# A change to a kernel

A Trainium2 kernel in Tile. Each change is traced through the code before it is run; then its result is given, and at the end why.

## The inputs

The reference program's inputs, by name, type and shape:

~~~text
x: float32 [4, 512, 512]
ctx_1024: float32 [4, 512, 256]
L0_attn_Wqkv_w: float32 [4096, 512]
L0_attn_Wqkv_b: float32 [4096]
L0_attn_lambda_q1: float32 [128]
L0_attn_lambda_k1: float32 [128]
L0_attn_lambda_q2: float32 [128]
L0_attn_lambda_k2: float32 [128]
L0_attn_subln_w: float32 [256]
L0_attn_out_w: float32 [512, 2048]
L0_attn_out_b: float32 [512]
L0_xattn_in_proj_w: float32 [512, 256]
L0_xattn_conv_w: float32 [512, 1, 4]
L0_xattn_conv_b: float32 [512]
L0_xattn_x_proj_w: float32 [48, 512]
L0_xattn_dt_proj_w: float32 [512, 16]
L0_xattn_dt_proj_b: float32 [512]
L0_xattn_A_log: float32 [512, 16]
L0_xattn_D: float32 [512]
L0_ffn_sw1: float32 [256, 512]
L0_ffn_swg: float32 [256, 512]
L0_ffn_sw2: float32 [512, 256]
L0_ffn_rw1: float32 [16, 256, 128]
L0_ffn_rwg: float32 [16, 256, 128]
L0_ffn_rw2: float32 [16, 128, 256]
L0_ffn_Wg: float32 [16, 512]
L0_ffn_Wdown: float32 [128, 512]
L0_ffn_Wup: float32 [512, 128]
L0_ffn_biases: float32 [16]
~~~

## The kernel

This version passes the check below. Lines that stand in the diff are not repeated here, as marked.

~~~python
import math
from contextlib import ExitStack
import concourse.bass as bass
import concourse.tile as tile
from concourse import mybir
from concourse.masks import make_causal_mask, make_identity
from concourse._compat import with_exitstack
F32 = mybir.dt.float32
AF = mybir.ActivationFunctionType
ALU = mybir.AluOpType
AX = mybir.AxisListType
PSUM = bass.MemoryType.PSUM
DRAM = bass.MemoryType.DRAM
P = 128
B, S, HID = 4, 512, 512
NT = S // P
NH, NG, HD = 8, 4, 128
LAMBDA_INIT = 0.8 - 0.6 * math.exp(-0.3 * 1)
EPS = 1e-5
CTX, DI, NST, DTR, KC = 256, 512, 16, 16, 4
# ... lines 21 to 34 stand in the diff
    tc: tile.TileContext,
    x, xT, ctxT,
    wqkvT, bqkv, bv, lam4, subln, owT, ob,
    inT, convw, convb, xpT, dtT, dtb, alog, dskip,
    sw1T, swgT, sw2T, rw1T, rwgT, rw2T, wgT, wdT, wuT, gbias,
    out,
):
    nc = tc.nc
# ... lines 43 to 50 stand in the diff
    make_identity(nc, ident)
    mhalf = const.tile([P, NT], F32, tag="mhalf", name="mhalf")
    nc.gpsimd.memset(mhalf, -0.5)
    one = const.tile([P, 1], F32, tag="one", name="one")
    nc.gpsimd.memset(one, 1.0)
# ... lines 56 to 343 stand in the diff
                nc.tensor.transpose(pt[:, i * P : (i + 1) * P], res[b][:, i, c * P : (c + 1) * P], ident)
            nc.scalar.copy(x2T[:, c, :], pt)
        pl = ps_m.tile([P, S], F32, tag="mm", name="ps_gate")
        for i in range(NT):
            for c in range(4):
                nc.tensor.matmul(
                    pl[:, i * NE : (i + 1) * NE], lhsT=x2T[:, c, i * P : (i + 1) * P], rhs=w_g[:, c, :],
                    start=(c == 0), stop=(c == 3),
                )
        pr = small.tile([P, NT, NE], F32, tag="pr", name="pr")
        nc.scalar.activation(pr.rearrange("p i e -> p (i e)"), pl[:, : NT * NE], AF.Sigmoid)
        sc = small.tile([P, NT, NE], F32, tag="sc", name="sc")
        nc.vector.tensor_tensor(sc, pr, gb.unsqueeze(1).to_broadcast([P, NT, NE]), ALU.add)
        m8 = small.tile([P, NT, 8], F32, tag="m8", name="m8")
        rp = small.tile([P, NT, NE], F32, tag="rp", name="rp")
        for i in range(NT):
            nc.vector.max(out=m8[:, i, :], in_=sc[:, i, :])
            nc.vector.match_replace(
                out=rp[:, i, :], in_to_replace=m8[:, i, :], in_values=sc[:, i, :], imm_value=-3e38
# ... lines 363 to 436 stand in the diff
        a = np.asarray(a).reshape(-1, P, *shape)
        return np.swapaxes(a, 0, 1)
    d = {
        "x": i["x"],
        "xT": np.swapaxes(i["x"], 1, 2),
        "ctxT": np.swapaxes(i["ctx_1024"], 1, 2),
        "wqkvT": i["L0_attn_Wqkv_w"].T,
        "bqkv": cols(i["L0_attn_Wqkv_b"]),
        "bv": i["L0_attn_Wqkv_b"][3072:],
        "lam4": np.concatenate([i[f"L0_attn_lambda_{n}"] for n in ("q1", "k1", "q2", "k2")]),
        "subln": cols(i["L0_attn_subln_w"]),
        "owT": i["L0_attn_out_w"].T,
        "ob": i["L0_attn_out_b"],
        "inT": i["L0_xattn_in_proj_w"].T,
        "convw": cols(i["L0_xattn_conv_w"], KC),
        "convb": cols(i["L0_xattn_conv_b"]),
        "xpT": i["L0_xattn_x_proj_w"].T,
        "dtT": i["L0_xattn_dt_proj_w"].T,
        "dtb": cols(i["L0_xattn_dt_proj_b"]),
        "alog": cols(i["L0_xattn_A_log"], NST),
        "dskip": cols(i["L0_xattn_D"]),
        "sw1T": i["L0_ffn_sw1"].T,
        "swgT": i["L0_ffn_swg"].T,
        "sw2T": i["L0_ffn_sw2"].T,
        "rw1T": i["L0_ffn_rw1"].transpose(2, 0, 1),
        "rwgT": i["L0_ffn_rwg"].transpose(2, 0, 1),
        "rw2T": i["L0_ffn_rw2"].reshape(NE, LAT, 2, P).transpose(3, 0, 2, 1),
        "wgT": i["L0_ffn_Wg"].T,
        "wdT": i["L0_ffn_Wdown"].T,
        "wuT": i["L0_ffn_Wup"].T,
        "gbias": i["L0_ffn_biases"],
    }
    return {k: np.ascontiguousarray(v) for k, v in d.items()}
def kernel(**inputs):
    import numpy as _np
    import concourse.bacc as _bacc
    from concourse.bass_utils import run_bass_kernel_spmd as _run
    nc = _bacc.Bacc("TRN2", target_bir_lowering=False, num_devices=1)
    arrays, args = {}, []
    for name, a in _layout({k: _np.asarray(v) for k, v in inputs.items()}).items():
        arrays[f"in_{name}_dram"] = a
        args.append(
            nc.dram_tensor(f"in_{name}_dram", a.shape, mybir.dt.from_np(a.dtype), kind="ExternalInput").ap()
        )
    args.append(nc.dram_tensor("out_0_dram", (B, S, HID), F32, kind="ExternalOutput").ap())
    with tile.TileContext(nc) as tc:
        decoder_kernel(tc, *args)
    r = _run(nc, [arrays], core_ids=[0])
    return r.results[0]["out_0_dram"]
~~~

## The check

Each version is built for the chip and then run in the instruction-level simulator with its race detector on. The run must end, and the outputs must be finite and agree with the reference within bounds. A version can fail by a data race, a semaphore race, a deadlock, NaN or inf, wrong values, a read of memory that it has not written, or a refusal by the build. The simulator fills memory that was never written with NaN and refuses most reads of bytes that still belong to an earlier tile. Tile gives a tile its slot at its first write; tiles of one tag take their slots in the order in which the code first writes them, while other ready work may be reordered; a deadlock over slots is found when the kernel is built. The race detector takes semaphore waits and drains, with what follows from them, as order. Queue order serves between TensorE's matmuls and transposes, except in the row-tile case below; on another engine it does not order a compute instruction's write after an earlier compute instruction's read, whatever the distance. It also counts as data races, when nothing orders them, two engines on one PSUM bank and 32-partition quadrant, reads included; two matmuls from different row tiles of one tiling mode into one bank and quadrant; and two Pool instructions in which different Q7 cores both read or both write the same 16 partitions, the cores being counted from each operand's start partition. A wait on an engine's compute instruction covers its earlier compute instructions. Most reads of SBUF or PSUM bytes last written under another tensor's name are refused, padding included.

## Change 1, to the kernel above

~~~diff
--- before.py
+++ after.py
@@ -21,14 +21,23 @@
 ND = DI // P
 LAT, FH, NE, SCALE = 128, 256, 16, 2.5
 NEG = -1e30
-def interleave(main, n_main, side, n_side):
-    done = 0
-    for k, _ in enumerate(main):
-        while done < n_side and done * n_main < (k + 1) * n_side:
+AHEAD = 1200
+PER_UNIT, PER_EXPERT = 54 / 160, 19 / 37
+def hurried(tc, steps, ahead):
+    while True:
+        with tc.high_priority(offset=ahead):
+            try:
+                next(steps)
+            except StopIteration:
+                return
+        yield
+def beside(main, side, per_main):
+    owed = 0.0
+    for _ in main:
+        owed += per_main
+        while owed >= 1:
             next(side, None)
-            done += 1
-    for _ in side:
-        pass
+            owed -= 1
 @with_exitstack
 def decoder_kernel(
     ctx: ExitStack,
@@ -43,8 +52,16 @@
     const = ctx.enter_context(tc.tile_pool(name="const", bufs=1))
     small = ctx.enter_context(tc.tile_pool(name="small", bufs=4))
     dram = ctx.enter_context(tc.tile_pool(name="scratch", bufs=1, space=DRAM))
-    def load(pool, shape, src, tag, bufs=None):
-        t = pool.tile(shape, F32, tag=tag, name=tag, bufs=bufs)
+    sp = ctx.enter_context(tc.tile_pool(name="scan", bufs=1))
+    wk_ = ctx.enter_context(tc.tile_pool(name="work", bufs=2))
+    wp = ctx.enter_context(tc.tile_pool(name="weights", bufs=1))
+    ps_s = ctx.enter_context(tc.tile_pool(name="ps_s", bufs=3, space=PSUM))
+    ps_t = ctx.enter_context(tc.tile_pool(name="ps_t", bufs=1, space=PSUM))
+    ps_o = ctx.enter_context(tc.tile_pool(name="ps_o", bufs=1, space=PSUM))
+    ps_m = ctx.enter_context(tc.tile_pool(name="ps_m", bufs=2, space=PSUM))
+    ps_x = ctx.enter_context(tc.tile_pool(name="ps_x", bufs=1, space=PSUM))
+    def load(pool, shape, src, tag, name=None, bufs=None):
+        t = pool.tile(shape, F32, tag=tag, name=name or tag, bufs=bufs)
         nc.sync.dma_start(out=t, in_=src)
         return t
     ident = const.tile([P, P], F32, tag="ident", name="ident")
@@ -56,288 +73,281 @@
     res = [const.tile([P, NT, HID], F32, tag=f"res{b}", name=f"res{b}") for b in range(B)]
     bc_d = [dram.tile([2, NST, S], F32, tag=f"bc{b}", name=f"bc_d{b}") for b in range(B)]
     y_d = [dram.tile([P, ND, S], F32, tag=f"y{b}", name=f"y_d{b}") for b in range(B)]
+    w_dr = [dram.tile([NE, S], F32, tag=f"w{b}", name=f"w_dr{b}") for b in range(B)]
+    das = [const.tile([P, 2, S], F32, tag=f"da{k}", name=f"da{k}") for k in range(3)]
+    for t in das:
+        nc.gpsimd.memset(t[:, 1, 0:1], 0.0)
     def layernorm(src, dst):
         st = small.tile([P, NT, 6], F32, tag="ln_st", name="ln_st")
         mv = small.tile([P, NT, 2], F32, tag="ln_mv", name="ln_mv")
         ve = small.tile([P, NT], F32, tag="ln_ve", name="ln_ve")
         rs = small.tile([P, NT], F32, tag="ln_rs", name="ln_rs")
+        nb = small.tile([P, NT], F32, tag="ln_nb", name="ln_nb")
         for i in range(NT):
             nc.vector.bn_stats(out=st[:, i, :], in_=src[:, i, :])
             nc.vector.bn_aggr(out=mv[:, i, :], in_=st[:, i, :])
         nc.vector.tensor_scalar(ve, mv[:, :, 1], EPS, None, ALU.add)
         nc.gpsimd.tensor_tensor(rs, ve, mhalf, ALU.pow)
-        for i in range(NT):
-            nc.vector.tensor_scalar(
-                dst[:, i, :], src[:, i, :], mv[:, i, 0:1], rs[:, i : i + 1], ALU.subtract, ALU.mult
+        nc.vector.scalar_tensor_tensor(nb, mv[:, :, 0], -1.0, rs, ALU.mult, ALU.mult)
+        for i in range(NT):
+            nc.scalar.activation(
+                dst[:, i, :], src[:, i, :], AF.Identity, bias=nb[:, i : i + 1], scale=rs[:, i : i + 1]
             )
-    with ExitStack() as st_a:
-        cA = st_a.enter_context(tc.tile_pool(name="cA", bufs=1))
-        wp = st_a.enter_context(tc.tile_pool(name="wA", bufs=1))
-        ap2 = st_a.enter_context(tc.tile_pool(name="attn", bufs=2))
-        mp = st_a.enter_context(tc.tile_pool(name="scan", bufs=1))
-        ps_s = st_a.enter_context(tc.tile_pool(name="ps_s", bufs=2, space=PSUM))
-        ps_t = st_a.enter_context(tc.tile_pool(name="ps_t", bufs=1, space=PSUM))
-        ps_o = st_a.enter_context(tc.tile_pool(name="ps_o", bufs=1, space=PSUM))
-        ps_m = st_a.enter_context(tc.tile_pool(name="ps_m", bufs=2, space=PSUM))
-        def load_group(g):
-            q = slice(g * 512, (g + 1) * 512)
-            k = slice(2048 + g * 256, 2048 + (g + 1) * 256)
-            v = slice(3072 + g * 256, 3072 + (g + 1) * 256)
-            wk = load(wp, [P, 4, 256], wqkvT[:, k].rearrange("(c p) n -> p c n", p=P), "wk")
-            wv = load(wp, [P, 4, 256], wqkvT[:, v].rearrange("(c p) n -> p c n", p=P), "wv")
-            wq = load(wp, [P, 4, 512], wqkvT[:, q].rearrange("(c p) n -> p c n", p=P), "wq")
-            ow = load(wp, [P, 4, HID], owT[g * 512 : (g + 1) * 512, :].rearrange("(c p) n -> p c n", p=P), "ow")
-            return wq, wk, wv, ow
-        def load_xT(b):
-            return load(ap2, [P, 4, S], xT[b].rearrange("(c p) t -> p c t", p=P), "xT")
-        bq = load(cA, [P, 32], bqkv, "bq")
-        w0 = load_group(0)
-        xT0 = load_xT(0)
-        w_in = load(cA, [P, 2, DI], inT.rearrange("(c p) n -> p c n", p=P), "w_in")
-        cw = load(cA, [P, ND, KC], convw, "cw")
-        cb = load(cA, [P, ND], convb, "cb")
-        w_xp = load(cA, [P, ND, 48], xpT.rearrange("(c p) n -> p c n", p=P), "w_xp")
-        w_dt = load(cA, [DTR, DI], dtT, "w_dt")
-        db = load(cA, [P, ND], dtb, "db")
-        dsk = load(cA, [P, ND], dskip, "dsk")
-        a_neg = load(cA, [P, ND, NST], alog, "a_neg")
-        nc.scalar.activation(a_neg, a_neg, AF.Exp)
-        nc.vector.tensor_scalar(a_neg, a_neg, -1.0, None, ALU.mult)
-        bvb = load(cA, [P, NG * 256], bv.partition_broadcast(P), "bvb")
-        obb = load(mp, [P, HID], ob.partition_broadcast(P), "row", bufs=4)
-        sub = load(cA, [P, 2], subln, "sub")
-        nc.vector.tensor_scalar(sub, sub, 1.0 - LAMBDA_INIT, None, ALU.mult)
-        lt = load(mp, [P, 4 * HD], lam4.partition_broadcast(P), "row", bufs=4)
-        lt = lt.rearrange("p (a c d) -> p a c d", a=2, c=2)
-        lp = mp.tile([P, 2, HD], F32, tag="row", name="lp", bufs=4)
-        ls = cA.tile([P, 2], F32, tag="ls", name="ls")
-        nlam = cA.tile([P, 1], F32, tag="nlam", name="nlam")
-        nc.vector.tensor_tensor(lp, lt[:, :, 0, :], lt[:, :, 1, :], ALU.mult)
-        nc.vector.tensor_reduce(ls, lp, AX.X, ALU.add)
-        nc.scalar.activation(ls, ls, AF.Exp)
-        nc.vector.tensor_tensor(nlam, ls[:, 1:2], ls[:, 0:1], ALU.subtract)
-        nc.vector.tensor_scalar(nlam, nlam, -LAMBDA_INIT, None, ALU.add)
-        mask = cA.tile([P, P], F32, tag="mask", name="mask")
-        make_causal_mask(nc, mask, NEG)
+    def load_qkv(g):
+        q = slice(g * 512, (g + 1) * 512)
+        k = slice(2048 + g * 256, 2048 + (g + 1) * 256)
+        v = slice(3072 + g * 256, 3072 + (g + 1) * 256)
+        wk = load(wp, [P, 4, 256], wqkvT[:, k].rearrange("(c p) n -> p c n", p=P), "wk")
+        wv = load(wp, [P, 4, 256], wqkvT[:, v].rearrange("(c p) n -> p c n", p=P), "wv")
+        wq = load(wp, [P, 4, 512], wqkvT[:, q].rearrange("(c p) n -> p c n", p=P), "wq")
+        return wq, wk, wv
+    def load_ow(g):
+        return load(wp, [P, 4, HID], owT[g * 512 : (g + 1) * 512, :].rearrange("(c p) n -> p c n", p=P), "ow")
+    def load_xT(b):
+        return load(wk_, [P, 4, S], xT[b].rearrange("(c p) t -> p c t", p=P), "t8", "xT", bufs=1)
+    xT0 = load_xT(0)
+    w0 = load_qkv(0)
+    bq = load(const, [P, 32], bqkv, "bq")
+    w_in = load(const, [P, 2, DI], inT.rearrange("(c p) n -> p c n", p=P), "w_in")
+    cw = load(const, [P, ND, KC], convw, "cw")
+    cb = load(const, [P, ND], convb, "cb")
+    cT0 = load(sp, [P, 2, S], ctxT[0].rearrange("(c p) t -> p c t", p=P), "pair", "cT", bufs=2)
+    bvb = load(const, [P, NG * 256], bv.partition_broadcast(P), "bvb")
+    w_xp = load(const, [P, ND, 48], xpT.rearrange("(c p) n -> p c n", p=P), "w_xp")
+    w_dt = load(const, [DTR, DI], dtT, "w_dt")
+    db = load(const, [P, ND], dtb, "db")
+    dsk = load(const, [P, ND], dskip, "dsk")
+    a_neg = load(const, [P, ND, NST], alog, "a_neg")
+    nc.scalar.activation(a_neg, a_neg, AF.Exp)
+    nc.vector.tensor_scalar(a_neg, a_neg, -1.0, None, ALU.mult)
+    sub = load(const, [P, 2], subln, "sub")
+    nc.vector.tensor_scalar(sub, sub, 1.0 - LAMBDA_INIT, None, ALU.mult)
+    lt = load(sp, [P, 4 * HD], lam4.partition_broadcast(P), "xm", "lt", bufs=2)
+    lt = lt.rearrange("p (a c d) -> p a c d", a=2, c=2)
+    lp = sp.tile([P, 2, HD], F32, tag="xm", name="lp", bufs=2)
+    ls = const.tile([P, 2], F32, tag="ls", name="ls")
+    nlam = const.tile([P, 1], F32, tag="nlam", name="nlam")
+    nc.vector.tensor_tensor(lp, lt[:, :, 0, :], lt[:, :, 1, :], ALU.mult)
+    nc.vector.tensor_reduce(ls, lp, AX.X, ALU.add)
+    nc.scalar.activation(ls, ls, AF.Exp)
+    nc.vector.tensor_tensor(nlam, ls[:, 1:2], ls[:, 0:1], ALU.subtract)
+    nc.vector.tensor_scalar(nlam, nlam, -LAMBDA_INIT, None, ALU.add)
+    mask = const.tile([P, S], F32, tag="mask", name="mask")
+    nc.gpsimd.memset(mask[:, : S - P], 0.0)
+    make_causal_mask(nc, mask[:, S - P :], NEG)
+    obb = load(wk_, [P, HID], ob.partition_broadcast(P), "pT", "obb")
+    for b in range(B):
+        nc.sync.dma_start(out=res[b], in_=x[b].rearrange("(i p) d -> p i d", p=P))
+        nc.gpsimd.tensor_tensor(res[b], res[b], obb.unsqueeze(1).to_broadcast([P, NT, HID]), ALU.add)
+    qk_scale = HD ** -0.5
+    def project_T(dst, w, n, xTb, col):
+        ps = ps_m.tile([P, S], F32, tag="mm", name="ps_qk")
+        for c in range(4):
+            nc.tensor.matmul(
+                ps, lhsT=w[:, c, n * P : (n + 1) * P], rhs=xTb[:, c, :], start=(c == 0), stop=(c == 3)
+            )
+        nc.scalar.activation(dst, ps, AF.Identity, bias=bq[:, col : col + 1])
+    def attention():
+        for g in range(NG):
+            wq, wk, wv = w0 if g == 0 else load_qkv(g)
+            ow = load_ow(g)
+            for b in range(B):
+                xTb = xT0 if g == 0 and b == 0 else load_xT(b)
+                kT = wk_.tile([P, 2, S], F32, tag="kT", name="kT")
+                for c in range(2):
+                    project_T(kT[:, c, :], wk, c, xTb, 16 + g * 2 + c)
+                v = wk_.tile([P, NT, 256], F32, tag="v", name="v")
+                for i in range(NT):
+                    ps = ps_m.tile([P, S], F32, tag="mm", name="ps_v")
+                    for c in range(4):
+                        nc.tensor.matmul(
+                            ps[:, :256], lhsT=xTb[:, c, i * P : (i + 1) * P], rhs=wv[:, c, :],
+                            start=(c == 0), stop=(c == 3),
+                        )
+                    nc.vector.tensor_tensor(
+                        v[:, i, :], ps[:, :256], bvb[:, g * 256 : (g + 1) * 256], ALU.add
+                    )
+                yield
+                qTs = []
+                for hh in range(2):
+                    qT = wk_.tile([P, 2, S], F32, tag="qT", name="qT")
+                    for c in range(2):
+                        project_T(qT[:, c, :], wq, hh * 2 + c, xTb, (g * 2 + hh) * 2 + c)
+                    qTs.append(qT)
+                oTs = []
+                for hh in range(2):
+                    qT = qTs[hh]
+                    o = wk_.tile([P, NT, 256], F32, tag="o", name="o")
+                    ms = small.tile([P, NT], F32, tag="ms", name="ms")
+                    for i in range(NT):
+                        w = (i + 1) * P
+                        nm = small.tile([P, 2], F32, tag="nm", name="nm")
+                        sm = small.tile([P, 2], F32, tag="sm", name="sm")
+                        e = wk_.tile([P, 2, S], F32, tag="e", name="e")
+                        for c in range(2):
+                            s = ps_s.tile([P, S], F32, tag="s", name="s")
+                            nc.tensor.matmul(
+                                s[:, :w], lhsT=qT[:, c, i * P : w], rhs=kT[:, c, :w], start=True, stop=True
+                            )
+                            nc.vector.tensor_tensor_reduce(
+                                out=e[:, c, :w], in0=s[:, :w], in1=mask[:, S - w :], scale=-qk_scale, scalar=3e38,
+                                op0=ALU.add, op1=ALU.min, accum_out=nm[:, c : c + 1],
+                            )
+                            nc.scalar.activation(
+                                e[:, c, :w], e[:, c, :w], AF.Exp, bias=nm[:, c : c + 1], scale=-1.0,
+                                accum_out=sm[:, c : c + 1],
+                            )
+                        rl = small.tile([P, 2], F32, tag="rl", name="rl")
+                        cf = small.tile([P, 1], F32, tag="cf", name="cf")
+                        nc.vector.reciprocal(rl, sm)
+                        nc.vector.scalar_tensor_tensor(
+                            cf, sm[:, 0:1], nlam, rl[:, 1:2], ALU.mult, ALU.mult
+                        )
+                        nc.vector.scalar_tensor_tensor(
+                            e[:, 0, :w], e[:, 1, :w], cf, e[:, 0, :w], ALU.mult, ALU.add
+                        )
+                        pt = ps_t.tile([P, S], F32, tag="tr", name="pt")
+                        for j in range(i + 1):
+                            nc.tensor.transpose(
+                                pt[:, j * P : (j + 1) * P], e[:, 0, j * P : (j + 1) * P], ident
+                            )
+                        pT = wk_.tile([P, S], F32, tag="pT", name="pT")
+                        nc.scalar.copy(pT[:, :w], pt[:, :w])
+                        po = ps_o.tile([P, 256], F32, tag="po", name="po")
+                        for j in range(i + 1):
+                            nc.tensor.matmul(
+                                po, lhsT=pT[:, j * P : (j + 1) * P], rhs=v[:, j, :],
+                                start=(j == 0), stop=(j == i),
+                            )
+                        nc.scalar.activation(o[:, i, :], po, AF.Copy, scale=rl[:, 0:1])
+                        sq = wk_.tile([P, 256], F32, tag="sq", name="sq", bufs=1)
+                        nc.scalar.activation(sq, o[:, i, :], AF.Square, accum_out=ms[:, i : i + 1])
+                        yield
+                    rs = small.tile([P, NT], F32, tag="rs", name="rs")
+                    nc.vector.tensor_scalar(ms, ms, 1.0 / 256, EPS, ALU.mult, ALU.add)
+                    nc.gpsimd.tensor_tensor(rs, ms, mhalf, ALU.pow)
+                    for i in range(NT):
+                        nc.scalar.activation(o[:, i, :], o[:, i, :], AF.Copy, scale=rs[:, i : i + 1])
+                    oT = wk_.tile([P, 2, S], F32, tag="oT", name="oT")
+                    for c in range(2):
+                        pt = ps_t.tile([P, S], F32, tag="tr", name="pt_o")
+                        for i in range(NT):
+                            nc.tensor.transpose(
+                                pt[:, i * P : (i + 1) * P], o[:, i, c * P : (c + 1) * P], ident
+                            )
+                        nc.scalar.activation(oT[:, c, :], pt, AF.Copy, scale=sub[:, c : c + 1])
+                    oTs.append(oT)
+                for i in range(NT):
+                    ps = ps_m.tile([P, HID], F32, tag="mm", name="ps_out")
+                    for c in range(4):
+                        nc.tensor.matmul(
+                            ps, lhsT=oTs[c // 2][:, c % 2, i * P : (i + 1) * P], rhs=ow[:, c, :],
+                            start=(c == 0), stop=(c == 3),
+                        )
+                    nc.vector.tensor_tensor(res[b][:, i, :], res[b][:, i, :], ps, ALU.add)
+                if g == NG - 1:
+                    layernorm(res[b], res[b])
+                yield
+    def scan():
+        turn = 0
         for b in range(B):
-            nc.sync.dma_start(out=res[b], in_=x[b].rearrange("(i p) d -> p i d", p=P))
-            nc.gpsimd.tensor_tensor(
-                res[b], res[b], obb.unsqueeze(1).to_broadcast([P, NT, HID]), ALU.add
+            cT = cT0 if b == 0 else load(
+                sp, [P, 2, S], ctxT[b].rearrange("(c p) t -> p c t", p=P), "pair", "cT", bufs=2
             )
-        qk_scale = HD ** -0.5
-        def project_T(dst, w, n, xTb, col):
-            ps = ps_m.tile([P, S], F32, tag="mm", name="ps_qk")
-            for c in range(4):
+            y = sp.tile([P, ND, S], F32, tag="y", name="y")
+            dt = sp.tile([P, ND, S], F32, tag="dt", name="dt")
+            du = sp.tile([P, ND, S], F32, tag="du", name="du")
+            for d in range(ND):
+                ps = ps_x.tile([P, S], F32, tag="x", name="ps_in")
+                for c in range(2):
+                    nc.tensor.matmul(
+                        ps, lhsT=w_in[:, c, d * P : (d + 1) * P], rhs=cT[:, c, :], start=(c == 0), stop=(c == 1)
+                    )
+                xm = sp.tile([P, S + KC - 1], F32, tag="xm", name="xm", bufs=2)
+                nc.gpsimd.memset(xm[:, : KC - 1], 0.0)
+                nc.scalar.copy(xm[:, KC - 1 :], ps)
+                cv = dt[:, d, :]
+                nc.vector.tensor_scalar(
+                    cv, xm[:, :S], cw[:, d, 0:1], cb[:, d : d + 1], ALU.mult, ALU.add
+                )
+                for k in range(1, KC):
+                    nc.vector.scalar_tensor_tensor(
+                        cv, xm[:, k : k + S], cw[:, d, k : k + 1], cv, ALU.mult, ALU.add
+                    )
+            yield
+            nc.scalar.activation(du, dt, AF.Sigmoid)
+            nc.gpsimd.tensor_tensor(y, dt, du, ALU.mult)
+            ps = ps_x.tile([P, S], F32, tag="x", name="ps_x")
+            for d in range(ND):
                 nc.tensor.matmul(
-                    ps, lhsT=w[:, c, n * P : (n + 1) * P], rhs=xTb[:, c, :], start=(c == 0), stop=(c == 3)
+                    ps[:48, :], lhsT=w_xp[:, d, :], rhs=y[:, d, :], start=(d == 0), stop=(d == ND - 1)
                 )
-            nc.scalar.activation(dst, ps, AF.Identity, bias=bq[:, col : col + 1])
-        def attention():
-            for g in range(NG):
-                wq, wk, wv, ow = w0 if g == 0 else load_group(g)
-                for b in range(B):
-                    xTb = xT0 if g == 0 and b == 0 else load_xT(b)
-                    kT = ap2.tile([P, 2, S], F32, tag="kT", name="kT")
-                    for c in range(2):
-                        project_T(kT[:, c, :], wk, c, xTb, 16 + g * 2 + c)
-                    v = ap2.tile([P, NT, 256], F32, tag="v", name="v")
-                    for i in range(NT):
-                        ps = ps_m.tile([P, S], F32, tag="mm", name="ps_v")
-                        for c in range(4):
-                            nc.tensor.matmul(
-                                ps[:, :256], lhsT=xTb[:, c, i * P : (i + 1) * P], rhs=wv[:, c, :],
-                                start=(c == 0), stop=(c == 3),
-                            )
-                        nc.vector.tensor_tensor(
-                            v[:, i, :], ps[:, :256], bvb[:, g * 256 : (g + 1) * 256], ALU.add
-                        )
-                    yield
-                    oTs = []
-                    for hh in range(2):
-                        qT = ap2.tile([P, 2, S], F32, tag="qT", name="qT")
-                        for c in range(2):
-                            project_T(qT[:, c, :], wq, hh * 2 + c, xTb, (g * 2 + hh) * 2 + c)
-                        o = ap2.tile([P, NT, 256], F32, tag="o", name="o")
-                        ms = small.tile([P, NT], F32, tag="ms", name="ms")
-                        for i in range(NT):
-                            w = (i + 1) * P
-                            s = ps_s.tile([P, 2, S], F32, tag="s", name="s")
-                            for c in range(2):
-                                nc.tensor.matmul(
-                                    s[:, c, :w], lhsT=qT[:, c, i * P : w], rhs=kT[:, c, :w], start=True, stop=True
-                                )
-                            nc.vector.tensor_tensor(
-                                s[:, :, i * P : w], s[:, :, i * P : w],
-                                mask.unsqueeze(1).to_broadcast([P, 2, P]), ALU.add,
-                            )
-                            nm = small.tile([P, 2], F32, tag="nm", name="nm")
-                            nc.vector.tensor_reduce(nm, s[:, :, :w], AX.X, ALU.max)
-                            nc.vector.tensor_scalar(nm, nm, -qk_scale, None, ALU.mult)
-                            e = ap2.tile([P, 2, S], F32, tag="e", name="e")
-                            sm = small.tile([P, 2], F32, tag="sm", name="sm")
-                            for c in range(2):
-                                nc.scalar.activation(
-                                    e[:, c, :w], s[:, c, :w], AF.Exp, bias=nm[:, c : c + 1], scale=qk_scale,
-                                    accum_out=sm[:, c : c + 1],
-                                )
-                            nc.vector.reciprocal(sm, sm)
-                            nc.vector.tensor_tensor(sm[:, 1:2], sm[:, 1:2], nlam, ALU.mult)
-                            nc.vector.tensor_scalar(e[:, 0, :w], e[:, 0, :w], sm[:, 0:1], None, ALU.mult)
-                            nc.vector.scalar_tensor_tensor(
-                                e[:, 0, :w], e[:, 1, :w], sm[:, 1:2], e[:, 0, :w], ALU.mult, ALU.add
-                            )
-                            pt = ps_t.tile([P, S], F32, tag="tr", name="pt")
-                            for j in range(i + 1):
-                                nc.tensor.transpose(
-                                    pt[:, j * P : (j + 1) * P], e[:, 0, j * P : (j + 1) * P], ident
-                                )
-                            pT = ap2.tile([P, S], F32, tag="pT", name="pT")
-                            nc.scalar.copy(pT[:, :w], pt[:, :w])
-                            po = ps_o.tile([P, 256], F32, tag="po", name="po")
-                            for j in range(i + 1):
-                                nc.tensor.matmul(
-                                    po, lhsT=pT[:, j * P : (j + 1) * P], rhs=v[:, j, :],
-                                    start=(j == 0), stop=(j == i),
-                                )
-                            nc.scalar.copy(o[:, i, :], po)
-                            sq = ap2.tile([P, 256], F32, tag="sq", name="sq")
-                            nc.scalar.activation(sq, o[:, i, :], AF.Square, accum_out=ms[:, i : i + 1])
-                            yield
-                        rs = small.tile([P, NT], F32, tag="rs", name="rs")
-                        nc.vector.tensor_scalar(ms, ms, 1.0 / 256, EPS, ALU.mult, ALU.add)
-                        nc.gpsimd.tensor_tensor(rs, ms, mhalf, ALU.pow)
-                        for i in range(NT):
-                            nc.vector.tensor_scalar(o[:, i, :], o[:, i, :], rs[:, i : i + 1], None, ALU.mult)
-                        oT = ap2.tile([P, 2, S], F32, tag="oT", name="oT", bufs=3)
-                        for c in range(2):
-                            pt = ps_t.tile([P, S], F32, tag="tr", name="pt_o")
-                            for i in range(NT):
-                                nc.tensor.transpose(
-                                    pt[:, i * P : (i + 1) * P], o[:, i, c * P : (c + 1) * P], ident
-                                )
-                            nc.scalar.activation(oT[:, c, :], pt, AF.Copy, scale=sub[:, c : c + 1])
-                        oTs.append(oT)
-                    for i in range(NT):
-                        ps = ps_m.tile([P, HID], F32, tag="mm", name="ps_out")
-                        for c in range(4):
-                            nc.tensor.matmul(
-                                ps, lhsT=oTs[c // 2][:, c % 2, i * P : (i + 1) * P], rhs=ow[:, c, :],
-                                start=(c == 0), stop=(c == 3),
-                            )
-                        nc.vector.tensor_tensor(res[b][:, i, :], res[b][:, i, :], ps, ALU.add)
-                    if g == NG - 1:
-                        layernorm(res[b], res[b])
-                    yield
-        def scan():
-            for b in range(B):
-                cT = load(mp, [P, 2, S], ctxT[b].rearrange("(c p) t -> p c t", p=P), "pair", bufs=2)
-                y = mp.tile([P, ND, S], F32, tag="y", name="y")
-                dt = mp.tile([P, ND, S], F32, tag="dt", name="dt")
-                du = mp.tile([P, ND, S], F32, tag="du", name="du")
-                for d in range(ND):
-                    ps = ps_m.tile([P, S], F32, tag="mm", name="ps_in")
-                    for c in range(2):
-                        nc.tensor.matmul(
-                            ps, lhsT=w_in[:, c, d * P : (d + 1) * P], rhs=cT[:, c, :], start=(c == 0), stop=(c == 1)
-                        )
-                    xm = mp.tile([P, S + KC - 1], F32, tag="xm", name="xm", bufs=2)
-                    nc.gpsimd.memset(xm[:, : KC - 1], 0.0)
-                    nc.scalar.copy(xm[:, KC - 1 :], ps)
-                    cv = dt[:, d, :]
-                    nc.vector.tensor_scalar(
-                        cv, xm[:, :S], cw[:, d, 0:1], cb[:, d : d + 1], ALU.mult, ALU.add
-                    )
-                    for k in range(1, KC):
-                        nc.vector.scalar_tensor_tensor(
-                            cv, xm[:, k : k + S], cw[:, d, k : k + 1], cv, ALU.mult, ALU.add
-                        )
+            xd = sp.tile([48, S], F32, tag="xd", name="xd")
+            nc.scalar.copy(xd, ps[:48, :])
+            nc.sync.dma_start(out=bc_d[b].rearrange("t n l -> (t n) l"), in_=xd[DTR:48, :])
+            yield
+            low = []
+            for d in range(ND):
+                ps = ps_x.tile([P, S], F32, tag="x", name="ps_dt")
+                nc.tensor.matmul(
+                    ps, lhsT=w_dt[:, d * P : (d + 1) * P], rhs=xd[:DTR, :], start=True, stop=True
+                )
+                t = du[:, d, :]
+                nc.scalar.activation(t, ps, AF.Abs, bias=db[:, d : d + 1])
+                nc.vector.tensor_scalar(dt[:, d, :], ps, db[:, d : d + 1], 0.0, ALU.add, ALU.max)
+                nc.scalar.activation(t, t, AF.Exp, scale=-1.0)
+                if d % 2 == 0:
+                    low.append(sp.tile([P, 2, S], F32, tag="h", name="lo", bufs=3))
+                lo = low[-1][:, d % 2, :]
+                nc.vector.tensor_scalar(lo, t, 1.0, -1.0, ALU.add, ALU.add)
+                nc.vector.tensor_tensor(lo, t, lo, ALU.subtract)
+            nc.scalar.activation(du, du, AF.Ln, bias=one)
+            for d in range(ND):
+                nc.gpsimd.tensor_tensor(du[:, d, :], du[:, d, :], low[d // 2][:, d % 2, :], ALU.add)
+                nc.gpsimd.tensor_tensor(dt[:, d, :], dt[:, d, :], du[:, d, :], ALU.add)
+                nc.gpsimd.tensor_tensor(du[:, d, :], dt[:, d, :], y[:, d, :], ALU.mult)
+                nc.vector.tensor_scalar(y[:, d, :], y[:, d, :], dsk[:, d : d + 1], None, ALU.mult)
+            for n in range(NST):
+                bc = sp.tile([P, 2, S], F32, tag="pair", name="bc", bufs=2)
+                nc.sync.dma_start(out=bc, in_=bc_d[b][:, n, :].partition_broadcast(P))
+                for d in range(0, ND, 2):
+                    h = sp.tile([P, 2, S], F32, tag="h", name="h", bufs=3)
+                    nc.vector.tensor_tensor(
+                        h, du[:, d : d + 2, :], bc[:, 0:1, :].to_broadcast([P, 2, S]), ALU.mult
+                    )
+                    da = das[turn % 3]
+                    turn += 1
+                    nc.scalar.activation(da[:, 0, :], dt[:, d, :], AF.Exp, scale=a_neg[:, d, n : n + 1])
+                    nc.scalar.activation(
+                        da[:, 1, 1:], dt[:, d + 1, 1:], AF.Exp, scale=a_neg[:, d + 1, n : n + 1]
+                    )
+                    hf = h.rearrange("p a t -> p (a t)")
+                    nc.vector.tensor_tensor_scan(
+                        hf, da.rearrange("p a t -> p (a t)"), hf, 0.0, ALU.mult, ALU.add
+                    )
+                    nc.vector.tensor_tensor(h, h, bc[:, 1:2, :].to_broadcast([P, 2, S]), ALU.mult)
+                    nc.vector.tensor_tensor(y[:, d : d + 2, :], y[:, d : d + 2, :], h, ALU.add)
                 yield
-                nc.scalar.activation(du, dt, AF.Sigmoid)
-                nc.gpsimd.tensor_tensor(y, dt, du, ALU.mult)
-                ps = ps_m.tile([P, S], F32, tag="mm", name="ps_x")
-                for d in range(ND):
-                    nc.tensor.matmul(
-                        ps[:48, :], lhsT=w_xp[:, d, :], rhs=y[:, d, :], start=(d == 0), stop=(d == ND - 1)
-                    )
-                xd = mp.tile([48, S], F32, tag="xd", name="xd")
-                nc.scalar.copy(xd, ps[:48, :])
-                nc.sync.dma_start(out=bc_d[b].rearrange("t n l -> (t n) l"), in_=xd[DTR:48, :])
-                yield
-                low = []
-                for d in range(ND):
-                    ps = ps_m.tile([P, S], F32, tag="mm", name="ps_dt")
-                    nc.tensor.matmul(
-                        ps, lhsT=w_dt[:, d * P : (d + 1) * P], rhs=xd[:DTR, :], start=True, stop=True
-                    )
-                    t = du[:, d, :]
-                    nc.scalar.activation(t, ps, AF.Abs, bias=db[:, d : d + 1])
-                    nc.vector.tensor_scalar(dt[:, d, :], ps, db[:, d : d + 1], 0.0, ALU.add, ALU.max)
-                    nc.scalar.activation(t, t, AF.Exp, scale=-1.0)
-                    lo = mp.tile([P, S], F32, tag="row", name="lo", bufs=4)
-                    nc.vector.tensor_scalar(lo, t, 1.0, -1.0, ALU.add, ALU.add)
-                    nc.vector.tensor_tensor(lo, t, lo, ALU.subtract)
-                    low.append(lo)
-                nc.scalar.activation(du, du, AF.Ln, bias=one)
-                for d in range(ND):
-                    nc.gpsimd.tensor_tensor(du[:, d, :], du[:, d, :], low[d], ALU.add)
-                    nc.gpsimd.tensor_tensor(dt[:, d, :], dt[:, d, :], du[:, d, :], ALU.add)
-                    nc.gpsimd.tensor_tensor(du[:, d, :], dt[:, d, :], y[:, d, :], ALU.mult)
-                    nc.vector.tensor_scalar(y[:, d, :], y[:, d, :], dsk[:, d : d + 1], None, ALU.mult)
-                for n in range(NST):
-                    bc = mp.tile([P, 2, S], F32, tag="pair", name="bc", bufs=2)
-                    nc.sync.dma_start(
-                        out=bc,
-                        in_=bc_d[b][:, n, :].partition_broadcast(P),
-                    )
-                    for d in range(0, ND, 2):
-                        h = mp.tile([P, 2, S], F32, tag="h", name="h", bufs=3)
-                        nc.vector.tensor_tensor(
-                            h, du[:, d : d + 2, :], bc[:, 0:1, :].to_broadcast([P, 2, S]), ALU.mult
-                        )
-                        for k in range(2):
-                            da = mp.tile([P, S], F32, tag="row", name="da", bufs=4)
-                            nc.scalar.activation(
-                                da, dt[:, d + k, :], AF.Exp, scale=a_neg[:, d + k, n : n + 1]
-                            )
-                            nc.vector.tensor_tensor_scan(h[:, k, :], da, h[:, k, :], 0.0, ALU.mult, ALU.add)
-                        nc.vector.tensor_tensor(h, h, bc[:, 1:2, :].to_broadcast([P, 2, S]), ALU.mult)
-                        nc.vector.tensor_tensor(y[:, d : d + 2, :], y[:, d : d + 2, :], h, ALU.add)
-                    yield
-                nc.sync.dma_start(out=y_d[b], in_=y)
-        interleave(attention(), NG * B * 10, scan(), B * (2 + NST))
-    fw = ctx.enter_context(tc.tile_pool(name="fw", bufs=1))
-    fp = ctx.enter_context(tc.tile_pool(name="ffn", bufs=2))
-    ps_t = ctx.enter_context(tc.tile_pool(name="ps_ft", bufs=2, space=PSUM))
-    ps_m = ctx.enter_context(tc.tile_pool(name="ps_fm", bufs=2, space=PSUM))
-    ps_g = ctx.enter_context(tc.tile_pool(name="ps_fg", bufs=3, space=PSUM))
-    ps_a = ctx.enter_context(tc.tile_pool(name="ps_fa", bufs=1, space=PSUM))
-    w_g = load(fw, [P, 4, NE], wgT.rearrange("(c p) n -> p c n", p=P), "w_g")
-    gb = load(fw, [P, NE], gbias.partition_broadcast(P), "gb")
-    w_d = load(fw, [P, 4, LAT], wdT.rearrange("(c p) n -> p c n", p=P), "w_d")
-    w_sg = load(fw, [P, 4, FH], swgT.rearrange("(c p) n -> p c n", p=P), "w_sg")
-    w_s1 = load(fw, [P, 4, FH], sw1T.rearrange("(c p) n -> p c n", p=P), "w_s1")
-    w_s2 = load(fw, [P, 2, HID], sw2T.rearrange("(c p) n -> p c n", p=P), "w_s2")
-    sel = fw.tile([NE, NE, P], F32, tag="sel", name="sel")
-    nc.vector.tensor_copy(sel, ident[:NE, :NE].unsqueeze(2).to_broadcast([NE, NE, P]))
+            nc.sync.dma_start(out=y_d[b], in_=y)
     def glu(pg, ph, dst):
-        r = fp.tile([P, S], F32, tag="relu", name="relu", bufs=3)
+        r = wk_.tile([P, S], F32, tag="e", name="relu")
         nc.scalar.activation(r, pg, AF.Relu)
-        nc.vector.scalar_tensor_tensor(r, pg, 0.0, r, ALU.max, ALU.mult)
+        nc.scalar.activation(r, r, AF.Square)
         nc.vector.tensor_tensor(dst, r, ph, ALU.mult)
     def prologue(b):
-        yb = fp.tile([P, ND, S], F32, tag="yb", name="yb")
-        nc.sync.dma_start(out=yb, in_=y_d[b])
-        sg = fp.tile([P, NT, HID], F32, tag="sg", name="sgx")
-        nc.scalar.activation(sg, res[b], AF.Sigmoid)
-        nc.gpsimd.tensor_tensor(sg, sg, res[b], ALU.mult)
-        nc.vector.tensor_tensor(yb, yb, sg, ALU.mult)
+        yb = load(wk_, [P, ND, S], y_d[b], "t8", "yb", bufs=1)
+        for i in range(NT):
+            sg = wk_.tile([P, HID], F32, tag="pT", name="sg")
+            nc.scalar.activation(sg, res[b][:, i, :], AF.Sigmoid)
+            nc.gpsimd.tensor_tensor(sg, sg, res[b][:, i, :], ALU.mult)
+            nc.vector.tensor_tensor(yb[:, i, :], yb[:, i, :], sg, ALU.mult)
         for i in range(NT):
             pt = ps_t.tile([P, HID], F32, tag="tr", name="pt_y")
             for d in range(ND):
                 nc.tensor.transpose(pt[:, d * P : (d + 1) * P], yb[:, d, i * P : (i + 1) * P], ident)
             nc.vector.tensor_tensor(res[b][:, i, :], res[b][:, i, :], pt, ALU.add)
         layernorm(res[b], res[b])
-        x2T = fp.tile([P, 4, S], F32, tag="x2T", name="x2T")
+        x2T = wk_.tile([P, 4, S], F32, tag="t8", name="x2T", bufs=1)
         for c in range(4):
             pt = ps_t.tile([P, S], F32, tag="tr", name="pt_x")
             for i in range(NT):
@@ -363,74 +373,89 @@
             )
         nc.vector.tensor_tensor(rp, rp, sc, ALU.not_equal)
         nc.vector.tensor_tensor(pr, pr, rp, ALU.mult)
-        sp = small.tile([P, NT], F32, tag="sp", name="sp")
-        nc.vector.tensor_reduce(sp, pr, AX.X, ALU.add)
-        nc.vector.reciprocal(sp, sp)
+        sp_ = small.tile([P, NT], F32, tag="sp", name="sp")
+        nc.vector.tensor_reduce(sp_, pr, AX.X, ALU.add)
+        nc.vector.reciprocal(sp_, sp_)
         nc.vector.scalar_tensor_tensor(
-            pr, pr, SCALE, sp.unsqueeze(2).to_broadcast([P, NT, NE]), ALU.mult, ALU.mult
+            pr, pr, SCALE, sp_.unsqueeze(2).to_broadcast([P, NT, NE]), ALU.mult, ALU.mult
         )
         pt = ps_t.tile([P, S], F32, tag="tr", name="pt_w")
         for i in range(NT):
             nc.tensor.transpose(pt[:NE, i * P : (i + 1) * P], pr[:, i, :], ident)
-        wT = fp.tile([NE, S], F32, tag="wT", name="wT")
-        nc.vector.tensor_copy(wT, pt[:NE, :])
+        wT = wk_.tile([NE, S], F32, tag="sq", name="wT", bufs=1)
+        nc.scalar.copy(wT, pt[:NE, :])
+        nc.sync.dma_start(out=w_dr[b], in_=wT)
         ps = ps_m.tile([P, S], F32, tag="mm", name="ps_lat")
         for c in range(4):
             nc.tensor.matmul(ps, lhsT=w_d[:, c, :], rhs=x2T[:, c, :], start=(c == 0), stop=(c == 3))
-        xl = fp.tile([P, S], F32, tag="xl", name="xl")
+        xl = wk_.tile([P, S], F32, tag="kT", name="xl")
         nc.scalar.copy(xl, ps)
-        sh = fp.tile([P, 2, S], F32, tag="sh", name="sh")
+        sh = wk_.tile([P, 2, S], F32, tag="v", name="sh")
         for k in range(2):
-            pg = ps_g.tile([P, S], F32, tag="gh", name="pg_s")
+            pg = ps_s.tile([P, S], F32, tag="s", name="pg_s")
             for c in range(4):
                 nc.tensor.matmul(
                     pg, lhsT=w_sg[:, c, k * P : (k + 1) * P], rhs=x2T[:, c, :], start=(c == 0), stop=(c == 3)
                 )
-            ph = ps_g.tile([P, S], F32, tag="gh", name="ph_s")
+            ph = ps_s.tile([P, S], F32, tag="s", name="ph_s")
             for c in range(4):
                 nc.tensor.matmul(
                     ph, lhsT=w_s1[:, c, k * P : (k + 1) * P], rhs=x2T[:, c, :], start=(c == 0), stop=(c == 3)
                 )
             glu(pg, ph, sh[:, k, :])
-        return wT, xl, sh
-    ahead = prologue(0)
-    w_u = load(fw, [P, HID], wuT, "w_u")
-    w_rg = load(fw, [P, NE, FH], rwgT, "w_rg")
-    w_r1 = load(fw, [P, NE, FH], rw1T, "w_r1")
-    w_r2 = load(fw, [P, NE, 2, LAT], rw2T, "w_r2")
-    for b in range(B):
-        wT, xl, sh = ahead
-        pa = ps_a.tile([P, S], F32, tag="pa", name="pa")
-        for e in range(NE):
-            if e == NE // 4 and b + 1 < B:
-                ahead = prologue(b + 1)
-            pw = ps_m.tile([P, S], F32, tag="mm", name="ps_w")
-            nc.tensor.matmul(pw, lhsT=sel[:, e, :], rhs=wT, start=True, stop=True)
-            xw = fp.tile([P, S], F32, tag="xw", name="xw", bufs=3)
-            nc.vector.tensor_tensor(xw, xl, pw, ALU.mult)
-            for k in range(2):
-                pg = ps_g.tile([P, S], F32, tag="gh", name="pg")
-                nc.tensor.matmul(pg, lhsT=w_rg[:, e, k * P : (k + 1) * P], rhs=xl, start=True, stop=True)
-                ph = ps_g.tile([P, S], F32, tag="gh", name="ph")
-                nc.tensor.matmul(ph, lhsT=w_r1[:, e, k * P : (k + 1) * P], rhs=xw, start=True, stop=True)
-                ht = fp.tile([P, S], F32, tag="ht", name="ht", bufs=3)
-                glu(pg, ph, ht)
-                nc.tensor.matmul(
-                    pa, lhsT=w_r2[:, e, k, :], rhs=ht,
-                    start=(e == 0 and k == 0), stop=(e == NE - 1 and k == 1),
-                )
-        aT = fp.tile([P, S], F32, tag="aT", name="aT")
-        nc.scalar.copy(aT, pa)
-        for i in range(NT):
-            po = ps_m.tile([P, HID], F32, tag="mm", name="ps_y")
-            for k in range(2):
-                nc.tensor.matmul(
-                    po, lhsT=sh[:, k, i * P : (i + 1) * P], rhs=w_s2[:, k, :], start=(k == 0), stop=False
-                )
-            nc.tensor.matmul(po, lhsT=aT[:, i * P : (i + 1) * P], rhs=w_u, start=False, stop=True)
-            nc.vector.tensor_tensor(res[b][:, i, :], res[b][:, i, :], po, ALU.add)
-        layernorm(res[b], res[b])
-        nc.sync.dma_start(out=out[b].rearrange("(i p) d -> p i d", p=P), in_=res[b])
+        return xl, sh
+    sc_steps = scan()
+    beside(hurried(tc, attention(), AHEAD), sc_steps, PER_UNIT)
+    w_g = load(wp, [P, 4, NE], wgT.rearrange("(c p) n -> p c n", p=P), "w_g")
+    gb = load(wp, [P, NE], gbias.partition_broadcast(P), "gb")
+    w_d = load(wp, [P, 4, LAT], wdT.rearrange("(c p) n -> p c n", p=P), "w_d")
+    w_sg = load(wp, [P, 4, FH], swgT.rearrange("(c p) n -> p c n", p=P), "wk", "w_sg")
+    w_s1 = load(wp, [P, 4, FH], sw1T.rearrange("(c p) n -> p c n", p=P), "wv", "w_s1")
+    w_s2 = load(wp, [P, 2, HID], sw2T.rearrange("(c p) n -> p c n", p=P), "wq", "w_s2")
+    w_u = load(wp, [P, HID], wuT, "ow", "w_u")
+    def feed():
+        ahead = prologue(0)
+        yield
+        for b in range(B):
+            xl, sh = ahead
+            pa = ps_o.tile([P, S], F32, tag="po", name="pa")
+            for e in range(NE):
+                if e == NE // 4 and b + 1 < B:
+                    ahead = prologue(b + 1)
+                w_e = wp.tile([P, 3, FH], F32, tag="w_e", name="w_e", bufs=2)
+                nc.sync.dma_start(out=w_e[:, 0, :], in_=rwgT[:, e, :])
+                nc.sync.dma_start(out=w_e[:, 1, :], in_=rw1T[:, e, :])
+                nc.sync.dma_start(out=w_e[:, 2, :].rearrange("p (k n) -> p k n", k=2), in_=rw2T[:, e, :, :])
+                wb = wk_.tile([P, S], F32, tag="qT", name="wb")
+                nc.sync.dma_start(out=wb, in_=w_dr[b][e, :].partition_broadcast(P))
+                xw = wk_.tile([P, S], F32, tag="oT", name="xw")
+                nc.gpsimd.tensor_tensor(xw, xl, wb, ALU.mult)
+                for k in range(2):
+                    pg = ps_s.tile([P, S], F32, tag="s", name="pg")
+                    nc.tensor.matmul(pg, lhsT=w_e[:, 0, k * P : (k + 1) * P], rhs=xl, start=True, stop=True)
+                    ph = ps_s.tile([P, S], F32, tag="s", name="ph")
+                    nc.tensor.matmul(ph, lhsT=w_e[:, 1, k * P : (k + 1) * P], rhs=xw, start=True, stop=True)
+                    ht = wk_.tile([P, S], F32, tag="o", name="ht")
+                    glu(pg, ph, ht)
+                    nc.tensor.matmul(
+                        pa, lhsT=w_e[:, 2, k * LAT : (k + 1) * LAT], rhs=ht,
+                        start=(e == 0 and k == 0), stop=(e == NE - 1 and k == 1),
+                    )
+                yield
+            aT = wk_.tile([P, S], F32, tag="pT", name="aT")
+            nc.scalar.copy(aT, pa)
+            for i in range(NT):
+                po = ps_m.tile([P, HID], F32, tag="mm", name="ps_y")
+                for k in range(2):
+                    nc.tensor.matmul(
+                        po, lhsT=sh[:, k, i * P : (i + 1) * P], rhs=w_s2[:, k, :], start=(k == 0), stop=False
+                    )
+                nc.tensor.matmul(po, lhsT=aT[:, i * P : (i + 1) * P], rhs=w_u, start=False, stop=True)
+                nc.vector.tensor_tensor(res[b][:, i, :], res[b][:, i, :], po, ALU.add)
+            layernorm(res[b], res[b])
+            nc.sync.dma_start(out=out[b].rearrange("(i p) d -> p i d", p=P), in_=res[b])
+            yield
+    beside(hurried(tc, feed(), AHEAD), sc_steps, PER_EXPERT)
 def _layout(i):
     import numpy as np
     def cols(a, *shape):
~~~

### Trace

1. The diff, hunk by hunk.
- `interleave` becomes `hurried` and `beside`, with rates 54/160 and 19/37.
- Pools: one lasting set, with PSUM `ps_s` 3, `ps_t` 1, `ps_o` 1, `ps_m` 2 and `ps_x` 1.
- New `w_dr` DRAM tiles and three lasting `das` tiles.
- `layernorm` applies its result on ScalarE through `nb`.
- Attention: a fused `tensor_tensor_reduce` with a wide `mask`, late normalisation by `rl`, and `t8` and `sq` with one slot.
- Scan: one 1024-long recurrence per pair of channels; `lo` shares tag `h`.
- FFN: working tiles reuse the attention tags, experts stream through `w_e`, and gate rows come by broadcast from `w_dr`.

2. PSUM. Every tile is at most [P, 512] fp32, one 2 KiB bank. 3+1+1+2+1 = 8 banks, exactly the total the Trainium skill's PSUM page gives. `po` [P,256] and `pa` [P,512] share one bank in sequence.

3. SBUF, rounding each small tile up to 32 bytes.
- const: ident 512, mhalf and one 64, res 32768, das 12288, bq 128, w_in 4096, cw 64, cb 32, bvb 4096, w_xp 768, w_dt 2048, db and dsk 64, a_neg 256, sub/ls/nlam 96, mask 2048. Sum 59328.
- scan: pair 8192, xm 2 x 2080 = 4160, y/dt/du 24576, xd 2048, h 12288. Sum 51264.
- work: t8 8192; kT, v, qT, o, e, oT 8192 each = 49152; pT 4096; sq 2048, set by `wT`. Sum 63488.
- weights: 4096 + 4096 + 8192 + 8192 + 256 + 64 + 2048 + 6144 = 33088.
- small: about 1344 x 4 = 5376.
- Total 212544. The SBUF page gives 224 - 16 KiB = 212992 as approximately usable. It fits by a few hundred bytes. The exact carveout is not in the printed lines, so a refusal for space remains possible.

4. Does the scan finish each `y_d[b]` before its prologue reads it in code order? Scan yields 18 times per batch, so the store to `y_d[b]` runs in step 18(b+1)+1: 19, 37, 55, 73. Attention yields 4*4*(1+8+1) = 160 times, giving 54 side steps, or 53 if float rounding leaves `owed` just under 1. So y_d[0] and y_d[1] are written before `feed`. `prologue(2)` runs at b=1, e=4, after 1+17+4 = 22 yields: 22*19/37 = 11.3, so step 64 at least, above 55. `prologue(3)` runs after 1+34+4 = 39 yields: 20.03, hence 20 steps, reaching 73 even from 53. The store in step 73 is traced before `load(wk_, [P, ND, S], y_d[b], ...)`. The margin is thin but sufficient.

5. `hurried` wraps only `next(steps)`; the scan's `next(side, None)` runs after the `yield`, outside the priority block. Priority moves ready work; dependencies on `y_d`, `res` and `w_dr` were recorded in trace order.

6. Can slots lock?
- `t8`, one slot: xT's last reads are the `wq` projections, then the next xT; later yb's last read is the `pt_y` transposes, before `x2T` is first written; x2T's last reads are the shared-expert matmuls, before the next yb.
- `kT` and `v`: xl and sh of b and b+1 live together in two slots; b+2 comes after b's last expert and its `ps_y`.
- `qT` and `oT`: two live per unit, two slots.
- `h`, three slots: two `lo` tiles plus one `h`.
- `pT`: obb dies after four adds; sg's are short; `aT` follows.
- `s`, three slots: pg and ph of one pair are consumed by `glu` without needing another pair.
- Scan tags and `ps_x` are disjoint from attention tags, so neither stream holds a slot the other needs. The `xm` tag has lt and lp dying in the setup. No cycle.

7. Softmax. For i=0, w=128 and `mask[:, 384:]` is the causal block; for i=2, w=384 starts at 128 with 256 zeros first; for i=3 the whole mask. `e = -(s+mask)*qk_scale`, and `nm = min` over it, seeded by 3e38, equals minus the scaled maximum. `Exp` with scale -1 and bias nm gives exp(scaled - max), masked terms going to 0. `cf = sm0*nlam/sm1`, then e0 + e1*cf, and `o` scaled by 1/sm0 gives e0/sm0 + nlam*e1/sm1, the old result. One PSUM input and one SBUF input meet the limit of at most one PSUM tensor input. The builder's own handling of `tensor_tensor_reduce` is not printed.

8. Does the long recurrence leak channel d into d+1? `das` gets `memset(t[:, 1, 0:1], 0.0)`, and the activations write `da[:, 0, :]` and `da[:, 1, 1:]`, leaving element 512 at 0. The state there is 0*prev + h, a fresh start; all 1024 elements are written under the same tile's name. The fourth turn reuses das[0]: an ACT write against a VectorE read, an access Tile tracks.

9. WAR on one engine. ACT overwriting `o` follows `rs`, which depends on `ms` from the Square that read `o`. The next `e` in the same slot is written after the PE transposes, which follow the VectorE sum. `relu` is squared in place on ACT, then read by VectorE before reuse. `sq` is only rewritten, never read, until `wT`, which ACT writes and a DMA reads.

10. `layernorm`: nb = mean*(-1)*rs, and Identity gives x*rs - mean*rs, correct in place because statistics were read first. `glu`: relu squared times ph, as before.

11. Experts: `rw2T[:, e]` is [P,2,128], matching the rearranged third row of `w_e`; slices k*LAT fit. `w_dr[b]` holds wT rows by expert and is stored in the prologue before any broadcast. `xw` on GpSimd takes SBUF operands only. `pa` starts once and stops at e=15, k=1; the prologue inside uses other banks. The `sel` matmul is gone with all its readers.

12. Names: `sp_` avoids shadowing pool `sp`; `wk_` avoids local `wk`. `w_sg`, `w_s1`, `w_s2` and `w_u` fit the slots of wk, wv, wq and ow, and wait for attention's last reads.

13. No certain fault was found. The riskiest new access is `prologue(3)` reading `y_d[3]`, closed by `PER_UNIT, PER_EXPERT = 54 / 160, 19 / 37`, which places step 73 in time. Residual risk is the build: SBUF within half a KiB of the approximate limit, then the fused reduce. The forecast is a pass.

Verdict before the run: it passes the check (chance of passing: 70 in 100).

### Result

The version passed the check. It also gave the right result on a Trainium2 chip.

## Why change 1 passed

A near version produced NaN or inf:

~~~text
NonfiniteError: y_d3_107 has 262144 nan elements, 100%
~~~

From that version to this one:

~~~diff
--- before.py
+++ after.py
@@ -23,5 +23,5 @@
 NEG = -1e30
 AHEAD = 1200
-PER_UNIT, PER_EXPERT = 54 / 160, 18 / 40
+PER_UNIT, PER_EXPERT = 54 / 160, 19 / 37
 def hurried(tc, steps, ahead):
     while True:
~~~

Tile records dependencies in the order the Python code issues accesses, so `y_d[3]` must be stored in that order before `prologue(3)` loads it. Nothing in the code checks this; the rates alone place the store.

`scan` yields 18 times a batch, so its stores run in side steps 19, 37, 55 and 73. Attention's 160 yields at 54/160 give 54 steps, or 53 if rounding falls short. `prologue(3)` is issued at `e == NE // 4` of b=2, after 1 + 17 + 17 + 4 = 39 yields of `feed`. At 19/37 that is 20.03, so 20 steps: 73 or 74 in all, and `nc.sync.dma_start(out=y_d[b], in_=y)` for b=3 has been issued.

At 18/40 the same point gives 17.55, so 17 steps: 70 or 71, short of 73. The load then precedes the store in code order and reads DRAM that nothing wrote. The message fits: `y_d3`, 262144 = 128 x 4 x 512 elements, 100% NaN. `prologue(2)` needs step 55 and has at least 62 even at the slower rate, so only `y_d3` is named.

The rule comes from the code (issue order) and the message; that never-written memory holds NaN is a rule of the check.

The trace in hindsight. The forecast was right. Step 4 decided it: 39 yields at 19/37 give 20 side steps, which reaches step 73 even from 53. The pass settles the doubt of step 3, where the recounted 212544 bytes stand a few hundred below the approximate limit, and that of step 7, where the builder's handling of `tensor_tensor_reduce` is not printed. Step 3 rested on an approximate carveout. Step 4 named the margin as thin; the near version shows that a slightly smaller rate falls short.

To carry over. Where a producer and a consumer of DRAM are interleaved as generators at fixed rates, count the producer's steps issued by each consumer's first read, rounded down, and compare with the step that holds the store.
